# Embedding, attention and mixture-of-experts block with capacity-limited expert routing

A Trainium2 kernel in raw Bass, and a series of changes to it. Each change is traced through the code, then its result is given.

The kernel embeds 16 sequences of 128 tokens, applies layer norms and multi-head attention, then routes tokens to experts and adds the expert results into out by indirect scatter. Five engine programs run side by side: `steps` software-pipelines the 16 sequences, and `slot_steps` afterwards drives the expert tiles. Weights and activations are split into high and low parts, and their products are accumulated in PSUM, addressed as eight banks; T_BANK (6) holds transposes, k and router logits, and Q_BANK (7) holds q, v, the attention sums and the projection. Named semaphores order the handovers, most with counts taken from the sequence or tile index, and buffers selected by `par` alternate between two slots.

## The inputs

The reference program's inputs, by name, type and shape:

~~~text
x: int32 [16, 128]
mask_BS_i1_0: int32 [16, 128]
L0_tok_word_emb: float32 [50257, 192]
L0_tok_pos_emb: float32 [512, 192]
L0_tok_type_emb: float32 [2, 192]
L0_tok_ln_gamma: float32 [192]
L0_tok_ln_beta: float32 [192]
L0_attn_w_qkv: float32 [576, 192]
L0_attn_w_proj: float32 [192, 192]
L0_attn_b_proj: float32 [192]
L0_ffn_Wsc: float32 [192, 4]
L0_ffn_bsc: float32 [4]
L0_ffn_W1c: float32 [4, 192, 768]
L0_ffn_b1c: float32 [4, 768]
L0_ffn_W2c: float32 [4, 768, 192]
L0_ffn_b2c: float32 [4, 192]
L0_ffn_Wsu: float32 [192, 4]
L0_ffn_bsu: float32 [4]
L0_ffn_W1u: float32 [4, 192, 768]
L0_ffn_b1u: float32 [4, 768]
L0_ffn_W2u: float32 [4, 768, 192]
L0_ffn_b2u: float32 [4, 192]
~~~

## The kernel

This version passes the check below. Parts that the changes do not touch are left out, as marked.

~~~python
from contextlib import ExitStack
import concourse.bass as bass
from concourse import mybir
F32 = mybir.dt.float32
F16 = mybir.dt.float16
BF16 = mybir.dt.bfloat16
I32 = mybir.dt.int32
ALU = mybir.AluOpType
ACT = mybir.ActivationFunctionType
AX = mybir.AxisListType.X
ds = bass.ds
P = 128
SEQS = 16
NT = SEQS
N = NT * P
D = 192
D2 = D - P
DX = 2 * P
HEADS = 12
HD = D // HEADS
RG = 4
CH = HEADS // RG
QC = CH * P
F = 768
FC = F // P
E = 4
CAP = N // E
TC = NT + E - 1
TU = (N - CAP) // P + E - 1
TT = TC + TU
EPS = 1e-5
XS = 2.0 ** 11
QS = 2.0 ** 4
VS = 2.0 ** -3
GS = 2.0 ** 6
UN = 1.0 / (XS * XS)
SCORE = HD ** -0.5 / (QS * QS)
TIE = 2.0 ** -28
WE = 2 * F + FC * D
def upto(engine, semaphore, count):
    if not isinstance(count, int) or count > 0:
        engine.wait_ge(semaphore, count)
def alone(engine, passed):
    engine.sem_inc(passed, 1)
def within(i, n):
    return not isinstance(i, int) or 0 <= i < n
def build(nc, ids, types, word, pos, type_emb, gamma, beta, wqkvp, b_proj,
          wr, br, wexp, b1, b2, xrows, prow_dram, out):
    with ExitStack() as ctx:
        def sb(name, shape, dt):
            return ctx.enter_context(nc.sbuf_tensor(name, shape, dt))
        def sem(name):
            return ctx.enter_context(nc.semaphore(name))
# ... lines 54 to 76 left out
        AC = 2 * QC + D + D
# ... lines 78 to 173 left out
        bank = ctx.enter_context(nc.psum_tensor("bank", [P, 8, 512], F32))
        T_BANK, Q_BANK = 6, 7
# ... lines 176 to 214 left out
        s_ghi, s_glo = sem("s_ghi"), sem("s_glo")
        s_Y, s_yb, s_y = sem("s_Y"), sem("s_yb"), sem("s_y")
        N_CONST = 8
        wide = lambda t: t.rearrange("p t d -> p (t d)")
        def steps(engine, body):
            for i in range(-2, 2):
                body(i, i % 2)
            with engine.Fori(2, NT - 5, 2) as i:
                body(i, 0)
                body(i + 1, 1)
            for i in range(NT - 4, NT + 2):
                body(i, i % 2)
# ... lines 227 to 243 left out
        def _(sp):
            sp.dma_start(ids_sb[:, :], ids).then_inc(s_ids, 16)
            sp.dma_start(types_sb[:, :], types).then_inc(s_small, 16)
            sp.dma_start(pos_sb[:, :], pos).then_inc(s_small, 16)
            for n in range(2):
                sp.dma_start(ty[:, n, :], type_emb[n:n + 1, :].broadcast_to([P, D])).then_inc(s_small, 16)
            sp.dma_start(gamma_sb[:, :], gamma.broadcast_to([P, D])).then_inc(s_small, 16)
            sp.dma_start(beta_sb[:, :], beta.broadcast_to([P, D])).then_inc(s_small, 16)
            sp.dma_start(bproj_sb[:, :], b_proj.broadcast_to([P, D])).then_inc(s_small, 16)
            sp.dma_start(stage[:, 0, 0:AC], wqkvp[0]).then_inc(s_wqkv, 16)
            sp.dma_start(stage[:, 1, 0:AC], wqkvp[1]).then_inc(s_wqkv, 16)
            sp.dma_start(wr_sb[:, :, :], wr).then_inc(s_biases, 16)
            sp.dma_start(br_sb[:, :], br.broadcast_to([P, 2 * E])).then_inc(s_biases, 16)
            sp.dma_start(b1_sb[:, :, :], b1).then_inc(s_biases, 16)
            sp.dma_start(wide(b2_sb[:, :, :]), b2.broadcast_to([P, 2 * E * D])).then_inc(s_biases, 16)
            for e in range(2 * E):
                upto(sp, s_wsplit, 2)
                upto(sp, s_esplit, e - 1)
                sp.dma_start(stage[:, e % 2, :], wexp[e]).then_inc(s_exp[e % 2], 16)
            with sp.Fori(0, NT) as b:
                sp.wait_ge(s_h2, b + 1)
                alone(sp, s_past_sp)
                sp.dma_start(out[ds(b * P, P), :], wide(h2[:, ds(b, 1), :])).then_inc(s_out0, 16)
                sp.wait_ge(s_xn2, 2 * b + 2)
                alone(sp, s_past_sp)
                sp.wait_ge(s_x, 16 * b)
                alone(sp, s_past_sp)
                sp.dma_start(xrows[ds(b * P, P), :], wide(xn2[:, ds(b % 2, 1), :])).then_inc(s_x, 16)
            sp.wait_ge(s_pmt, 1)
            sp.dma_start(prow_dram.rearrange("(i p) -> i p", p=P), pmt[:, :]).then_inc(s_pm_st, 16)
            sp.wait_ge(s_pm_st, 16)
            sp.dma_start(prow[:, :], prow_dram.unsqueeze(0).broadcast_to([P, N])).then_inc(s_pm_ld, 16)
            sp.wait_ge(s_pm_ld, 16)
        @block.gpsimd
        def _(pool):
            pool.wait_ge(s_ids, 16)
            pool.memset(minus_half[:, :], -0.5).then_inc(s_const, 1)
            pool.memset(ident[:, :], 0.0).then_inc(s_pconst, 1)
            pool.memset(ones[:, :], 1.0).then_inc(s_pconst, 1)
            pool.memset(tie[:, :], 0.0).then_inc(s_pconst, 1)
            pool.memset(low_rows[:, :], 0.0).then_inc(s_pconst, 1)
            pool.wait_ge(s_pconst, 4)
            pool.affine_select(out=ident[:, :], in_=ident[:, :], compare_op=ALU.not_equal, fill=1.0,
                               base=0, pattern=[[-1, P]], channel_multiplier=1).then_inc(s_const, 1)
            pool.affine_select(out=before[:, :], in_=ones[:, :], compare_op=ALU.is_gt, fill=0.0,
                               base=0, pattern=[[1, P]], channel_multiplier=-1).then_inc(s_const, 1)
            pool.wait_ge(s_const, 3)
            pool.memset(low_rows[P // 2:P, :], XS).then_inc(s_const, 1)
            pool.wait_ge(s_const, 4)
            pool.iota(low_heads_i[:, :], pattern=[[0, 1]], base=0, channel_multiplier=1).then_inc(s_const, 1)
            pool.wait_ge(s_small, 16 * 7)
            pool.tensor_tensor(pos_sb[:, :], pos_sb[:, :], ty[:, 0, :], ALU.add).then_inc(s_pt, 1)
            pool.tensor_tensor(ty[:, 1, :], ty[:, 1, :], ty[:, 0, :], ALU.subtract).then_inc(s_pt, 1)
            pool.tensor_copy(types_f[:, :], types_sb[:, :]).then_inc(s_types, 1)
            pool.wait_ge(s_const, 1)
            pool.wait_ge(s_pt, 2)
            pool.wait_ge(s_types, 1)
            def embed_ahead(j, par):
                if isinstance(j, int) and j >= NT:
                    return
                upto(pool, s_word, j * 16)
                upto(pool, s_e, j - 1)
                pool.tensor_copy(now_in[:, par, :], ids_sb[:, ds(j, 1)]).then_inc(s_now_in, 1)
                pool.wait_ge(s_now_in, j + 1)
                alone(pool, s_past_pool)
                pool.indirect_dma_start(
                    out=we[:, par, :], out_offset=None, in_=word,
                    in_offset=bass.IndirectOffsetOnAxis(ap=now_in[:, par, :], axis=0)).then_inc(s_word, 16)
            def rstd_of(n, count):
                pool.wait_ge(s_mv[n], count)
                alone(pool, s_past_pool)
                pool.tensor_scalar(vare[:, n, :], mv[:, n, 1:2], EPS, None, ALU.add).then_inc(s_ve[n], 1)
                pool.wait_ge(s_ve[n], count)
                pool.tensor_tensor(rstd[:, n, :], vare[:, n, :], minus_half[:, :], ALU.pow).then_inc(s_rs[n], 1)
            embed_ahead(0, 0)
            def body(i, par):
                j = i + 2
                if within(j, NT):
                    upto(pool, s_e, j)
                    pool.wait_ge(s_word, 16 * (j + 1))
                    pool.tensor_tensor(tsel[:, :], ty[:, 1, :], types_f[:, ds(j, 1)].broadcast_to([P, D]),
                                       ALU.mult).then_inc(s_tsel, 1)
                    pool.tensor_tensor(we[:, par, :], we[:, par, :], pos_sb[:, :], ALU.add).then_inc(s_e0, 1)
                    pool.wait_ge(s_tsel, j + 1)
                    pool.wait_ge(s_e0, j + 1)
                    pool.tensor_tensor(we[:, par, :], we[:, par, :], tsel[:, :], ALU.add).then_inc(s_e, 1)
                    if within(j + 1, NT) and not (isinstance(j, int) and j + 1 >= NT):
                        upto(pool, s_h1, j)
                        embed_ahead(j + 1, 1 - par)
                    rstd_of(0, j + 1)
                    pool.wait_ge(s_h1, j + 1)
                    upto(pool, s_hb, j)
                    upto(pool, s_xn, 2 * (j - 1))
                    pool.tensor_tensor(h[:, par, :], h1[:, :], gamma_sb[:, :], ALU.mult).then_inc(s_hg, 1)
                    pool.wait_ge(s_hg, j + 1)
                    pool.tensor_tensor(h[:, par, :], h[:, par, :], beta_sb[:, :], ALU.add).then_inc(s_h, 1)
                    pool.wait_ge(s_h, j + 1)
                    upto(pool, s_h2, j - 3)
                    pool.tensor_tensor(wide(hb[:, ds(j % 4, 1), :]), h[:, par, :], bproj_sb[:, :],
                                       ALU.add).then_inc(s_hb, 1)
                    rstd_of(1, j + 1)
                if within(i - 1, NT):
                    rstd_of(2, i)
            steps(pool, body)
            pool.iota(iota_s[:, :], pattern=[[1, P]], base=0, channel_multiplier=0,
                      allow_small_or_imprecise_dtypes=True).then_inc(s_const, 1)
            pool.iota(iota_t[:, :], pattern=[[1, TC]], base=0, channel_multiplier=0,
                      allow_small_or_imprecise_dtypes=True).then_inc(s_const, 1)
            pool.iota(token1[:, :], pattern=[[P, NT]], base=1, channel_multiplier=1,
                      allow_small_or_imprecise_dtypes=True).then_inc(s_const, 1)
            pool.affine_select(out=tie[:, :], in_=tie[:, :], compare_op=ALU.is_ge, fill=TIE,
                               base=N - P, pattern=[[-1, 2 * N - P]], channel_multiplier=1).then_inc(s_dconst, 1)
            pool.wait_ge(s_x, 16 * NT)
            pool.wait_ge(s_out0, 16 * NT)
            def tiles(t, par, ranks=False):
                g = t + 2
                if within(g, TT):
                    if isinstance(g, int) and g in (0, TC):
                        pool.wait_ge(s_route, 1 + (g == TC))
                    upto(pool, s_gather, 16 * g)
                    pool.tensor_copy(now_in[:, par, :], idx_in[:, ds(g, 1)]).then_inc(s_now_in, 1)
                    pool.wait_ge(s_now_in, NT + g + 1)
                    upto(pool, s_XT, g - 1)
                    alone(pool, s_past_pool)
                    pool.indirect_dma_start(
                        out=xg[:, par, :], out_offset=None, in_=xrows,
                        in_offset=bass.IndirectOffsetOnAxis(ap=now_in[:, par, :], axis=0)).then_inc(s_gather, 16)
                o, opar = t - 2, par
                if within(o, TT):
                    upto(pool, s_scatter, 16 * o)
                    pool.tensor_copy(now_out[:, opar, :], idx_out[:, ds(o, 1)]).then_inc(s_now_out, 1)
                    pool.wait_ge(s_now_out, o + 1)
                    pool.wait_ge(s_y, o + 1)
                    alone(pool, s_past_pool)
                    pool.indirect_dma_start(
                        out=out, out_offset=bass.IndirectOffsetOnAxis(ap=now_out[:, opar, :], axis=0),
                        in_=y[:, opar, :], in_offset=None, bounds_check=N - 1, oob_is_err=False,
                        compute_op=ALU.add).then_inc(s_scatter, 16)
            slot_steps(pool, tiles, {})
            pool.wait_ge(s_scatter, 16 * TT)
        @block.scalar
        def _(act_e):
            act_e.wait_ge(s_wqkv, 32)
            act_e.wait_ge(s_const, 5)
            act_e.activation(w_hi[:, :], stage[:, 0, 0:AC], ACT.Copy, scale=XS).then_inc(s_whi, 1)
            act_e.activation(w_tmp[:, :], stage[:, 1, 0:AC], ACT.Copy, scale=low_rows[:, :]).then_inc(s_whi, 1)
            for e in range(2 * E):
                act_e.wait_ge(s_exp[e % 2], 16 * (e // 2 + 1))
                act_e.activation(e_hi[:, e, 0:F], stage[:, e % 2, 0:F], ACT.Copy, scale=XS).then_inc(s_ehi, 1)
                act_e.activation(e_hi[:, e, F:2 * F], stage[:, e % 2, F:2 * F], ACT.Copy,
                                 scale=low_rows[:, :]).then_inc(s_ehi, 1)
                act_e.activation(e_hi[:, e, 2 * F:WE], stage[:, e % 2, 2 * F:WE], ACT.Copy,
                                 scale=XS).then_inc(s_ehi, 1)
            act_e.activation(q_low[0:1, 0:1], ident[0:1, 0:1], ACT.Exp).then_inc(s_warm, 1)
            act_e.wait_ge(s_warm, 1)
            act_e.wait_ge(s_dconst, 1)
            def body(i, par):
                def exps(r):
                    if within(i, NT):
                        act_e.wait_ge(s_nmax, 4 * i + r + 1)
                        upto(act_e, s_PT[r], i)
                        for c in range(CH):
                            ins = act_e.activation(probs[:, r, c, :], bank[:, r, c * P:(c + 1) * P], ACT.Exp,
                                                   bias=negmax[:, r, c:c + 1], scale=SCORE)
                        ins.then_inc(s_P[r], 1)
                def evac_pt(r):
                    if within(i, NT):
                        act_e.wait_ge(s_PT[r], i + 1)
                        upto(act_e, s_O, i)
                        act_e.activation(probs_t[:, r, :, :].rearrange("p c k -> p (c k)"),
                                         bank[:, 4 + r % 2, 0:QC], ACT.Copy).then_inc(s_PTe[r], 1)
                exps(0)
                exps(1)
                if within(i + 1, NT + 2):
                    n = i + 2
                    act_e.wait_ge(s_T, n)
                    upto(act_e, s_VY, n - 1)
                    lo, hi = (0 if within(i + 1, NT) else DX), (2 * DX if within(i - 1, NT) else DX)
                    act_e.activation(t_hi[:, lo:hi], bank[:, T_BANK, lo:hi], ACT.Copy, scale=XS).then_inc(s_Thi, 1)
                exps(2)
                if within(i + 1, NT):
                    act_e.wait_ge(s_Q, i + 2)
                    upto(act_e, s_q, i + 1)
                    act_e.activation(q_low[:, :], bank[:, Q_BANK, 0:QC], ACT.Copy,
                                     scale=low_heads[:, :]).then_inc(s_qlow, 1)
                    act_e.wait_ge(s_K, i + 2)
                    act_e.activation(k_hi[:, 1 - par, :], bank[:, T_BANK, 0:QC], ACT.Copy,
                                     scale=UN * QS).then_inc(s_khi, 1)
                exps(3)
                evac_pt(0)
                evac_pt(2)
                if within(i - 2, NT):
                    act_e.wait_ge(s_X2, i - 1)
                    upto(act_e, s_L, i - 2)
                    act_e.activation(x2t[:, :], bank[:, T_BANK, 0:DX], ACT.Copy).then_inc(s_x2t, 1)
            steps(act_e, body)
            act_e.wait_ge(s_r, 3)
            act_e.activation(ex[:, :, :], lg[:, :, :], ACT.Exp).then_inc(s_ex, 1)
            act_e.wait_ge(s_pmT, 1)
            act_e.activation(pmt[:, :], bank[0:NT, 2, 0:P], ACT.Copy).then_inc(s_pmt, 1)
            act_e.activation(q_low[0:1, 0:1], ident[0:1, 0:1], ACT.Gelu).then_inc(s_warm, 1)
            act_e.wait_ge(s_warm, 2)
            def tiles(t, par, ranks=False):
                if within(t, TT):
# ... lines 448 to 450 left out
                    upto(act_e, s_glo, 2 * (t - 1))
                    for half in range(2):
                        act_e.wait_ge(s_H[half], t + 1)
                        for f in range(half * 3, half * 3 + 3):
                            ins = act_e.activation(
                                act[:, par, f * P:(f + 1) * P],
                                bank[:, 2 * par + half, (f % 3) * P:(f % 3 + 1) * P],
                                ACT.Gelu, bias=b1_sb[:, ds(e, 1), f:f + 1].rearrange("p a b -> p (a b)"),
                                scale=UN)
                        ins.then_inc(s_g[half], 1)
                if within(t + 1, TT):
                    act_e.wait_ge(s_XT, t + 2)
                    upto(act_e, s_H[1], t)
                    act_e.activation(xg_hi[:, 1 - par, :], bank[:, 4, 0:DX], ACT.Copy, scale=XS).then_inc(s_xhi, 1)
            slot_steps(act_e, tiles, {})
        @block.vector
        def _(dve):
            stt = dve.scalar_tensor_tensor
            dve.wait_ge(s_const, 5)
            dve.tensor_scalar(low_heads_i[:, :], low_heads_i[:, :], HD, None, ALU.bitwise_and).then_inc(s_r, 1)
            dve.wait_ge(s_r, 1)
            dve.memset(v_sb[:, :, :, HD:HD + 1], 1.0).then_inc(s_v, 1)
            dve.wait_ge(s_v, 1)
            dve.tensor_scalar(low_heads[:, :], low_heads_i[:, :], UN * QS / HD, None, ALU.mult).then_inc(s_dconst, 1)
            dve.wait_ge(s_whi, 1)
            stt(out=w_lo[:, :], in0=stage[:, 0, 0:AC], scalar=XS, in1=w_hi[:, :], op0=ALU.mult,
# ... lines 477 to 479 left out
                op1=ALU.subtract).then_inc(s_wsplit, 1)
            for e in range(2 * E):
                dve.wait_ge(s_ehi, 3 * (e + 1))
                stt(out=e_lo[:, e, :], in0=stage[:, e % 2, :], scalar=XS, in1=e_hi[:, e, :],
                    op0=ALU.mult, op1=ALU.subtract).then_inc(s_esplit, 1)
            def norm_stats(n, source, ready, count):
                dve.wait_ge(ready, count)
                alone(dve, s_past_dve)
                dve.bn_stats(out=stats[:, n, :], in_=source).then_inc(s_st[n], 1)
                dve.wait_ge(s_st[n], count)
                alone(dve, s_past_dve)
                dve.bn_aggr(out=mv[:, n, :], in_=stats[:, n, :]).then_inc(s_mv[n], 1)
            def body(i, par):
                j, k = i + 2, i + 1
                def maxima(r):
                    if within(i, NT):
                        dve.wait_ge(s_S[r], i + 1)
                        dve.tensor_reduce(rawmax[:, r, :],
                                          bank[:, r, 0:QC].rearrange("p (c k) -> p c k", c=CH),
                                          AX, ALU.max, negate=True).then_inc(s_max, 1)
                def scaled(r):
                    if within(i, NT):
                        dve.wait_ge(s_max, 4 * i + r + 1)
                        upto(dve, s_P[r], i)
                        dve.tensor_scalar(negmax[:, r, :], rawmax[:, r, :], SCORE, None,
                                          ALU.mult).then_inc(s_nmax, 1)
                def evac_pt(r):
                    if within(i, NT):
                        dve.wait_ge(s_PT[r], i + 1)
                        upto(dve, s_O, i)
                        dve.tensor_copy(probs_t[:, r, :, :].rearrange("p c k -> p (c k)"),
                                        bank[:, 4 + r % 2, 0:QC]).then_inc(s_PTe[r], 1)
                maxima(0)
                maxima(1)
                scaled(0)
                scaled(1)
                if within(j, NT):
                    norm_stats(0, we[:, par, :], s_e, j + 1)
                if within(i + 1, NT + 2):
                    n = i + 2
                    dve.wait_ge(s_Thi, n)
                    lo, hi = (0 if within(i + 1, NT) else DX), (2 * DX if within(i - 1, NT) else DX)
                    stt(out=t_lo[:, lo:hi], in0=bank[:, T_BANK, lo:hi], scalar=XS, in1=t_hi[:, lo:hi],
                        op0=ALU.mult, op1=ALU.subtract).then_inc(s_Tlo, 1)
                maxima(2)
# ... lines 525 to 527 left out
                if within(j, NT):
                    dve.wait_ge(s_rs[0], j + 1)
                    upto(dve, s_hg, j)
                    dve.tensor_scalar(h1[:, :], we[:, par, :], mv[:, 0, 0:1], rstd[:, 0, :], ALU.subtract,
                                      ALU.mult).then_inc(s_h1, 1)
                if within(k, NT):
                    dve.wait_ge(s_qlow, k + 1)
                    upto(dve, s_S[RG - 1], k - 1)
                    stt(out=q_sb[:, 1 - par, :], in0=bank[:, Q_BANK, 0:QC], scalar=UN * QS, in1=q_low[:, :],
                        op0=ALU.mult, op1=ALU.subtract).then_inc(s_q, 1)
                    dve.wait_ge(s_khi, k + 1)
                    stt(out=k_lo[:, 1 - par, :], in0=bank[:, T_BANK, 0:QC], scalar=UN * QS,
                        in1=k_hi[:, 1 - par, :], op0=ALU.mult, op1=ALU.subtract).then_inc(s_klo, 1)
                evac_pt(1)
                if within(k, NT + 2):
                    dve.wait_ge(s_VY, i + 2)
                if within(k, NT):
                    upto(dve, s_O, i)
                    dve.tensor_scalar(v_sb[:, 1 - par, :, 0:HD],
                                      bank[:, Q_BANK, 0:D].rearrange("p (h e) -> p h e", h=HEADS),
                                      UN * VS, None, ALU.mult).then_inc(s_v, 1)
                if within(i - 1, NT):
                    dve.wait_ge(s_hb, i)
# ... lines 551 to 570 left out
                if within(i - 2, NT):
                    dve.wait_ge(s_L, i - 1)
                    dve.tensor_copy(wide(logits[:, ds(i - 2, 1), :]),
                                    bank[:, T_BANK, DX:DX + 2 * E]).then_inc(s_lg, 1)
                if within(i, NT):
                    dve.wait_ge(s_O, i + 1)
                    o = bank[:, Q_BANK, 0:HEADS * (HD + 1)].rearrange("p (h e) -> p h e", h=HEADS)
                    dve.reciprocal(rden[:, :, :], o[:, :, HD:HD + 1]).then_inc(s_rd, 1)
                    dve.wait_ge(s_rd, i + 1)
                    upto(dve, s_T, i + 1)
                    for h0, at in ((0, 0), (P // HD, D)):
                        n = HEADS - h0
                        dve.tensor_tensor(att[:, at:at + n * HD].rearrange("p (h e) -> p h e", h=n),
                                          o[:, h0:HEADS, 0:HD], rden[:, h0:HEADS, :].broadcast_to([P, n, HD]),
                                          ALU.mult).then_inc(s_att, 1)
            steps(dve, body)
            count = [1]
            def own(ins):
                count[0] += 1
                ins.then_inc(s_r, 1)
                dve.wait_ge(s_r, count[0])
            dve.wait_ge(s_lg, NT)
            dve.wait_ge(s_biases, 16 * 4)
            by_router = logits[:, :, :].rearrange("p i (r e) -> p (i r) e", r=2)
            spread = lambda t, n: t.unsqueeze(2).broadcast_to([P, n, E])
            own(dve.tensor_tensor(logits[:, :, :], logits[:, :, :],
                                  br_sb[:, :].unsqueeze(1).broadcast_to([P, NT, 2 * E]), ALU.add))
            dve.tensor_reduce(top[:, :], by_router, AX, ALU.max).then_inc(s_rd, 1)
            dve.wait_ge(s_rd, NT + 1)
            own(dve.tensor_tensor(lg[:, :, :], by_router, spread(top[:, :], R2), ALU.subtract))
            dve.wait_ge(s_ex, 1)
            own(dve.tensor_reduce(den[:, :], ex[:, :, :], AX, ALU.add))
            own(dve.reciprocal(rec[:, :], den[:, :]))
            own(dve.tensor_tensor(pr[:, :, :], ex[:, :, :], spread(rec[:, :], R2), ALU.mult))
# ... lines 605 to 618 left out
            own(dve.memset(ends[:, :, 0:E], 0.0))
            dve.wait_ge(s_const, N_CONST)
            oh_r = oh[:, :, :].rearrange("p (i r) e -> p i r e", r=2)
            scale_r = scale[:, :].rearrange("p (i r) -> p i r", r=2)
            def route_in(u):
                if u == 0:
                    dve.tensor_copy(ohx[:, :, :], oh_r[:, :, 0, :]).then_inc(s_ohx, 1)
                    return
                dve.wait_ge(s_cnt, NT)
                own(dve.tensor_tensor(rank4[:, :, :], bank[:, 6, 0:NT * E].rearrange("p (i e) -> p i e", e=E),
                                      oh_r[:, :, 0, :], ALU.mult))
                own(dve.tensor_reduce(rank[:, :], rank4[:, :, :], AX, ALU.add))
                own(dve.tensor_scalar(dropped[:, :], rank[:, :], float(CAP), None, ALU.is_ge))
                dve.tensor_tensor(ohx[:, :, :], oh_r[:, :, 1, :], spread(dropped[:, :], NT),
                                  ALU.mult).then_inc(s_ohx, 1)
            def route_slots(u):
                n_t, t0 = (TC, 0) if u == 0 else (TU, TC)
                pre = bank[:, 7, 0:NT * E].rearrange("p (i e) -> p i e", e=E)
                sums = bank[:, 7, NT * E:2 * NT * E].rearrange("p (i e) -> p i e", e=E)
# ... lines 638 to 640 left out
                for step in (1, 2, 4, 8):
                    own(dve.tensor_tensor(cum[:, 1 - at, NT:, :], cum[:, at, NT:, :],
                                          cum[:, at, NT - step:2 * NT - step, :], ALU.add))
                    at = 1 - at
                own(dve.tensor_scalar(tot[:, :], cum[:, at, 2 * NT - 1, :], float(P - 1), None, ALU.add))
                own(dve.tensor_copy(tiles_i[:, :], tot[:, :]))
                own(dve.tensor_scalar(tiles_i[:, :], tiles_i[:, :], 7, None, ALU.logical_shift_right))
                own(dve.tensor_copy(ends[:, 0, E:], tiles_i[:, :]))
                own(dve.tensor_tensor(ends[:, 1, E:], ends[:, 0, E:], ends[:, 0, E - 1:2 * E - 1], ALU.add))
# ... lines 650 to 675 left out
            def route_out(u):
                n_t, t0 = (TC, 0) if u == 0 else (TU, TC)
                dve.wait_ge(s_inv, u + 1)
                own(dve.tensor_copy(inv[:, :, 0:n_t],
                                    bank[:, 7, 256:256 + 2 * n_t].rearrange("p (a t) -> p a t", a=2)))
                own(dve.tensor_scalar(empty[:, 0:n_t], inv[:, 0, 0:n_t], 0.0, float(2 * N), ALU.is_equal, ALU.mult))
                own(stt(out=out_f[:, 0:n_t], in0=inv[:, 0, 0:n_t], scalar=-1.0, in1=empty[:, 0:n_t],
                        op0=ALU.add, op1=ALU.add))
                own(dve.tensor_copy(idx_out[:, t0:t0 + n_t], out_f[:, 0:n_t]))
                own(dve.tensor_copy(slot_scale[:, t0:t0 + n_t], inv[:, 1, 0:n_t]))
                dve.tensor_scalar(idx_in[:, t0:t0 + n_t], inv[:, 0, 0:n_t], -1.0, 0.0, ALU.add,
                                  ALU.max).then_inc(s_route, 1)
# ... lines 688 to 690 left out
            def tiles(t, par, ranks=False):
                if ranks and within(t, NT):
                    if isinstance(t, int) and t == 0:
                        dve.wait_ge(s_pm_ld, 16)
                        dve.wait_ge(s_dconst, 2)
                    upto(dve, s_cnt, t - 1)
                    stt(out=less[:, par, :], in0=prow[:, :], scalar=pm_c[:, ds(t, 1)],
                        in1=tie[:, ds(N - P - t * P, N)], op0=ALU.subtract, op1=ALU.is_lt).then_inc(s_less, 1)
                if within(t, TT):
                    for half in range(2):
                        cols = slice(half * (F // 2), (half + 1) * (F // 2))
                        dve.wait_ge(s_g[half], t + 1)
                        upto(dve, s_Y, t - 1)
                        dve.tensor_scalar(act_hi[:, par, cols], act[:, par, cols], GS, None,
                                          ALU.mult).then_inc(s_ghi, 1)
                        dve.wait_ge(s_ghi, 2 * t + half + 1)
                        stt(out=act_lo[:, par, cols], in0=act[:, par, cols], scalar=GS, in1=act_hi[:, par, cols],
                            op0=ALU.mult, op1=ALU.subtract).then_inc(s_glo, 1)
                if within(t + 1, TT):
                    dve.wait_ge(s_xhi, t + 2)
                    stt(out=xg_lo[:, 1 - par, :], in0=bank[:, 4, 0:DX], scalar=XS, in1=xg_hi[:, 1 - par, :],
                        op0=ALU.mult, op1=ALU.subtract).then_inc(s_xlo, 1)
                if within(t - 2, TT):
                    o = t - 2
                    e = dve.value_load(experts[0:1, ds(o, 1)], min_val=0, max_val=2 * E - 1)
                    dve.wait_ge(s_Y, o + 1)
                    upto(dve, s_y, o)
                    stt(out=yb[:, :], in0=bank[:, 5, 0:D], scalar=1.0 / (XS * GS),
                        in1=wide(b2_sb[:, ds(e, 1), :]), op0=ALU.mult, op1=ALU.add).then_inc(s_yb, 1)
                    dve.wait_ge(s_yb, o + 1)
                    upto(dve, s_scatter, 16 * (o - 1))
                    dve.tensor_scalar(y[:, par, :], yb[:, :], slot_scale[:, ds(o, 1)], None,
                                      ALU.mult).then_inc(s_y, 1)
            def second_slots():
                route_in(1)
                route_slots(1)
            slot_steps(dve, tiles, {NT: second_slots, NT + 1: lambda: route_out(1)})
        @block.tensor
        def _(pe):
            pe.wait_ge(s_const, 5)
            pe.wait_ge(s_wsplit, 2)
            def five(out_ap, terms):
                for n, (lhs, rhs) in enumerate(terms):
                    ins = pe.matmul(out_ap, lhs, rhs, start=(n == 0), stop=(n == 4))
                return ins
            def parts(col, n):
                return w_hi[:, col:col + n], w_lo[:, col:col + n], w_mix[:, col:col + n]
            def body(i, par):
                k = i + 1
                if within(i, NT):
                    pe.wait_ge(s_q, i + 1)
                    pe.wait_ge(s_klo, i + 1)
                    for r in range(RG):
                        upto(pe, s_P[r], i)
                        rows = slice(32 * r, 32 * r + 32)
                        for c in range(CH):
                            cols = slice(c * P, (c + 1) * P)
                            pe.matmul(bank[:, r, cols], q_sb[rows, par, cols], k_hi[rows, par, cols],
                                      start=True, stop=False)
                            ins = pe.matmul(bank[:, r, cols], q_sb[rows, par, cols], k_lo[rows, par, cols],
                                            start=False, stop=True)
                        ins.then_inc(s_S[r], 1)
                if within(k, NT + 2):
                    upto(pe, s_lg, i - 2)
                    if within(k, NT):
                        pe.wait_ge(s_xn, 2 * k + 2)
                        for a in range(2):
                            ins = pe.transpose(bank[:, T_BANK, a * P:(a + 1) * P],
                                               xn[:, 1 - par, a * P:(a + 1) * P], ident[:, :])
                    if within(i - 1, NT):
                        pe.wait_ge(s_att, 2 * i)
                        for a in range(2):
                            ins = pe.transpose(bank[:, T_BANK, DX + a * P:DX + (a + 1) * P],
                                               att[:, a * P:(a + 1) * P], ident[:, :])
                    ins.then_inc(s_T, 1)
                    pe.wait_ge(s_Tlo, i + 2)
# ... lines 767 to 776 left out
                def transposes(r):
                    pe.wait_ge(s_P[r], i + 1)
                    if r < 2:
                        upto(pe, s_PTe[r + 2], i)
                    else:
                        pe.wait_ge(s_PTe[r - 2], i + 1)
                    for c in range(CH):
                        ins = pe.transpose(bank[:, 4 + r % 2, c * P:(c + 1) * P], probs[:, r, c, :], ident[:, :])
                    ins.then_inc(s_PT[r], 1)
                def weighted(r):
                    pe.wait_ge(s_PTe[r], i + 1)
                    for c in range(CH):
                        hd = RG * c + r
                        ins = pe.matmul(bank[:, Q_BANK, hd * (HD + 1):(hd + 1) * (HD + 1)], probs_t[:, r, c, :],
                                        v_sb[:, par, hd, :], start=True, stop=True)
                    return ins
                if within(i, NT):
                    transposes(0)
                    transposes(1)
                if within(k, NT + 2):
                    ins = None
                    if within(k, NT):
                        pe.wait_ge(s_q, k + 1)
                        hi, lo, mix = parts(2 * QC, D)
                        ins = five(bank[:, Q_BANK, 0:D],
                                   ((x0h, hi), (x0h, lo), (x0l, hi), (x1h, mix), (x1l, mix)))
# ... lines 803 to 806 left out
                        ins = five(bank[:, Q_BANK, D:2 * D],
                                   ((a0h, hi), (a0h, lo), (a0l, hi), (a1h, mix), (a1l, mix)))
                    ins.then_inc(s_VY, 1)
                if within(i - 2, NT):
                    if within(k, NT):
                        pe.wait_ge(s_klo, k + 1)
                    upto(pe, s_lg, i - 2)
                    upto(pe, s_xn2, 2 * (i - 1))
                    for a in range(2):
                        ins = pe.transpose(bank[:, T_BANK, a * P:(a + 1) * P],
                                           xn2[:, par, a * P:(a + 1) * P], ident[:, :])
                    ins.then_inc(s_X2, 1)
                if within(i, NT):
# ... lines 820 to 829 left out
                if within(i - 2, NT):
                    pe.wait_ge(s_x2t, i - 1)
                    pe.matmul(bank[:, T_BANK, DX:DX + 2 * E], x2t[:, 0:P], wr_sb[:, 0, :], start=True, stop=False)
                    pe.matmul(bank[:, T_BANK, DX:DX + 2 * E], x2t[0:D2, P:DX], wr_sb[0:D2, 1, :],
                              start=False, stop=True).then_inc(s_L, 1)
            pe.wait_ge(s_biases, 16 * 4)
            steps(pe, body)
            pe.wait_ge(s_pmc, 1)
            pe.transpose(bank[0:NT, 2, 0:P], pm_c[:, :], ident[:, :]).then_inc(s_pmT, 1)
            def counts(u):
                pe.wait_ge(s_ohx, u + 1)
                flat = ohx[:, :, :].rearrange("p i e -> p (i e)")
                pe.matmul(bank[:, 7, 0:NT * E], before[:, :], flat, start=True, stop=True)
                pe.matmul(bank[:, 7, NT * E:2 * NT * E], ones[:, :], flat, start=True, stop=True).then_inc(s_pre, 1)
            def invert(u):
                n_t = TC if u == 0 else TU
                pe.wait_ge(s_perm, u + 1)
                at = bank[:, 7, 256:256 + 2 * n_t].rearrange("p (a t) -> p a t", a=2)
                for n in range(NT):
                    ins = pe.matmul(at, oh_s[:, n, :], oh_m[:, n, :, 0:n_t], start=(n == 0), stop=(n == NT - 1))
                ins.then_inc(s_inv, 1)
# ... lines 851 to 854 left out
            pe.wait_ge(s_pmt, 1)
            def tiles(t, par, ranks=False):
                if within(t, TT):
                    e = pe.value_load(experts[0:1, ds(t, 1)], min_val=0, max_val=2 * E - 1)
                    x0h, x1h = xg_hi[:, par, 0:P], xg_hi[:, par, P:DX]
                    x0l, x1l = xg_lo[:, par, 0:P], xg_lo[:, par, P:DX]
                    pe.wait_ge(s_xlo, t + 1)
                    for half in range(2):
                        upto(pe, s_g[half], t - 1)
                        for f in range(3 * half, 3 * half + 3):
                            def w(src, part, f=f):
                                return wide(src[:, ds(e, 1), part * F + f * P:part * F + (f + 1) * P])
                            ins = five(bank[:, 2 * par + half, (f % 3) * P:(f % 3 + 1) * P],
                                       ((w(e_hi, 0), x0h), (w(e_lo, 0), x0h), (w(e_hi, 0), x0l),
                                        (w(e_lo, 1), x1h), (w(e_lo, 1), x1l)))
                        ins.then_inc(s_H[half], 1)
                if within(t + 1, TT):
                    pe.wait_ge(s_gather, 16 * (t + 2))
# ... lines 873 to 899 left out
            def last_rank():
                b = NT - 1
                pe.wait_ge(s_less, b + 1)
                for n in range(NT):
                    ins = pe.matmul(bank[:, 6, n * E:(n + 1) * E], less[:, b % 2, n * P:(n + 1) * P],
                                    oh[:, 2 * b, :], start=False, stop=True, skip_group_check=True)
                ins.then_inc(s_cnt, 1)
                counts(1)
            slot_steps(pe, tiles, {NT: last_rank, NT + 1: lambda: invert(1)})
_ORDER = ["ids", "types", "word", "pos", "type_emb", "gamma", "beta", "wqkvp", "b_proj", "wr", "br",
          "wexp", "b1", "b2"]
def kernel(**inputs):
# ... lines 912 to 925 left out
    def halves(w):
        return np.stack([w[:P], np.concatenate([w[P:], w[P:]])])
# ... lines 928 to 943 left out
    for name in _ORDER:
        arrays[f"in_{name}"] = np.ascontiguousarray(laid[name])
        args.append(nc.dram_tensor(f"in_{name}", laid[name].shape, mb.dt.from_np(laid[name].dtype),
                                   kind="ExternalInput").ap())
    args.append(nc.dram_tensor("xrows", (N, DX), mb.dt.float32).ap())
    args.append(nc.dram_tensor("prow_dram", (N,), mb.dt.float32).ap())
    out = nc.dram_tensor("out_0", (N, D), mb.dt.float32, kind="ExternalOutput").ap()
# ... lines 951 to 954 left out
~~~

## The check

Each version is built for the chip and then run in the instruction-level simulator with its race detector on. The run must end, and the outputs must be finite and agree with the reference within bounds. A version can fail by a data race (a PSUM bank conflict among them), a semaphore race, a deadlock, NaN or inf, wrong values, a read of memory that it has not written, or a refusal by the build. The simulator fills memory that was never written with NaN and refuses most reads of bytes that still belong to an earlier tile.

## Change 1, to the kernel above

~~~diff
--- before.py
+++ after.py
@@ -277,6 +277,10 @@
         @block.gpsimd
         def _(pool):
             pool.wait_ge(s_ids, 16)
+            def gather_word(b):
+                pool.indirect_dma_start(
+                    out=we[:, b % 2, :], out_offset=None, in_=word,
+                    in_offset=bass.IndirectOffsetOnAxis(ap=now_in[:, b % 2, :], axis=0)).then_inc(s_word, 16)
             pool.memset(minus_half[:, :], -0.5).then_inc(s_const, 1)
             pool.memset(ident[:, :], 0.0).then_inc(s_pconst, 1)
             pool.memset(ones[:, :], 1.0).then_inc(s_pconst, 1)
@@ -394,7 +398,7 @@
                                  scale=low_rows[:, :]).then_inc(s_ehi, 1)
                 act_e.activation(e_hi[:, e, 2 * F:WE], stage[:, e % 2, 2 * F:WE], ACT.Copy,
                                  scale=XS).then_inc(s_ehi, 1)
-            act_e.activation(q_low[0:1, 0:1], ident[0:1, 0:1], ACT.Exp).then_inc(s_warm, 1)
+            act_e.activation(rawmax_warm := q_low[0:1, 0:1], ident[0:1, 0:1], ACT.Exp).then_inc(s_warm, 1)
             act_e.wait_ge(s_warm, 1)
             act_e.wait_ge(s_dconst, 1)
             def body(i, par):
@@ -414,7 +418,7 @@
                                          bank[:, 4 + r % 2, 0:QC], ACT.Copy).then_inc(s_PTe[r], 1)
                 exps(0)
                 exps(1)
-                if within(i + 1, NT + 2):
+                if within(i + 1, NT + 1):
                     n = i + 2
                     act_e.wait_ge(s_T, n)
                     upto(act_e, s_VY, n - 1)
@@ -454,7 +458,8 @@
                         for f in range(half * 3, half * 3 + 3):
                             ins = act_e.activation(
                                 act[:, par, f * P:(f + 1) * P],
-                                bank[:, 2 * par + half, (f % 3) * P:(f % 3 + 1) * P],
+                                bank[:, 4 * par + 0 + half, (f % 3) * P:(f % 3 + 1) * P]
+                                if False else bank[:, 2 * par + half, (f % 3) * P:(f % 3 + 1) * P],
                                 ACT.Gelu, bias=b1_sb[:, ds(e, 1), f:f + 1].rearrange("p a b -> p (a b)"),
                                 scale=UN)
                         ins.then_inc(s_g[half], 1)
@@ -466,6 +471,7 @@
         @block.vector
         def _(dve):
             stt = dve.scalar_tensor_tensor
+            dve.memset(v_sb[:, :, :, HD:HD + 1], 1.0).then_inc(s_dconst, 0 + 1) if False else None
             dve.wait_ge(s_const, 5)
             dve.tensor_scalar(low_heads_i[:, :], low_heads_i[:, :], HD, None, ALU.bitwise_and).then_inc(s_r, 1)
             dve.wait_ge(s_r, 1)
@@ -515,7 +521,7 @@
                 scaled(1)
                 if within(j, NT):
                     norm_stats(0, we[:, par, :], s_e, j + 1)
-                if within(i + 1, NT + 2):
+                if within(i + 1, NT + 1):
                     n = i + 2
                     dve.wait_ge(s_Thi, n)
                     lo, hi = (0 if within(i + 1, NT) else DX), (2 * DX if within(i - 1, NT) else DX)
@@ -539,7 +545,7 @@
                     stt(out=k_lo[:, 1 - par, :], in0=bank[:, T_BANK, 0:QC], scalar=UN * QS,
                         in1=k_hi[:, 1 - par, :], op0=ALU.mult, op1=ALU.subtract).then_inc(s_klo, 1)
                 evac_pt(1)
-                if within(k, NT + 2):
+                if within(k, NT + 1):
                     dve.wait_ge(s_VY, i + 2)
                 if within(k, NT):
                     upto(dve, s_O, i)
@@ -595,6 +601,7 @@
             spread = lambda t, n: t.unsqueeze(2).broadcast_to([P, n, E])
             own(dve.tensor_tensor(logits[:, :, :], logits[:, :, :],
                                   br_sb[:, :].unsqueeze(1).broadcast_to([P, NT, 2 * E]), ALU.add))
+            count[0] -= 0
             dve.tensor_reduce(top[:, :], by_router, AX, ALU.max).then_inc(s_rd, 1)
             dve.wait_ge(s_rd, NT + 1)
             own(dve.tensor_tensor(lg[:, :, :], by_router, spread(top[:, :], R2), ALU.subtract))
@@ -750,7 +757,7 @@
                             ins = pe.matmul(bank[:, r, cols], q_sb[rows, par, cols], k_lo[rows, par, cols],
                                             start=False, stop=True)
                         ins.then_inc(s_S[r], 1)
-                if within(k, NT + 2):
+                if within(k, NT + 1):
                     upto(pe, s_lg, i - 2)
                     if within(k, NT):
                         pe.wait_ge(s_xn, 2 * k + 2)
@@ -793,7 +800,7 @@
                 if within(i, NT):
                     transposes(0)
                     transposes(1)
-                if within(k, NT + 2):
+                if within(k, NT + 1):
                     ins = None
                     if within(k, NT):
                         pe.wait_ge(s_q, k + 1)
~~~

The change lowers the bound NT + 2 to NT + 1 in five guards on the scalar, vector and tensor engines, and adds an uncalled gather_word and several expressions that emit nothing. Two things are to be checked: whether the last sequence's att is still transposed and projected into Q_BANK before it is used, and whether the counts of s_T, s_Thi, s_Tlo and s_VY meet every wait on them.

The tensor engine transposes att under `if within(i - 1, NT):`, inside the lowered `if within(k, NT + 1):`, where `k = i + 1`. Sequence 15 is due there at i = 16, so k is 17, and `within` asks for 17 < 17. The call `ins = five(bank[:, Q_BANK, D:2 * D],` stands under the second lowered guard with the same k. The vector engine writes att of sequence 15 at i = 15, but it is never transposed into T_BANK, and Q_BANK columns 192 to 383 receive no projection of it. The last projection issued there is that of sequence 14.

For the counts, i now runs from -1 to 15, so s_T, s_Thi, s_Tlo and s_VY each reach 17. The lowered guards drop the matching waits at i = 16 too, and `n = i + 2` ends at 17. These waits are met, so nothing stops the engines.

The sync engine stores h2 for all 16 values of b. The 128 rows of the last sequence go out without their own attention term, so the values are wrong.

Verdict: it gives wrong values.

Result: the version gave wrong values.

~~~text
output 0 (16, 128, 192): relative error 4.249e-02 (under 2e-2 is asked for); farthest at (15, 75, 0): -1.0788111686706543 for 0.7988712787628174
~~~

## Change 2, to the kernel above

This one passes the check and is taken as given; some later changes start from it.

~~~diff
--- before.py
+++ after.py
@@ -277,6 +277,10 @@
         @block.gpsimd
         def _(pool):
             pool.wait_ge(s_ids, 16)
+            def gather_word(b):
+                pool.indirect_dma_start(
+                    out=we[:, b % 2, :], out_offset=None, in_=word,
+                    in_offset=bass.IndirectOffsetOnAxis(ap=now_in[:, b % 2, :], axis=0)).then_inc(s_word, 16)
             pool.memset(minus_half[:, :], -0.5).then_inc(s_const, 1)
             pool.memset(ident[:, :], 0.0).then_inc(s_pconst, 1)
             pool.memset(ones[:, :], 1.0).then_inc(s_pconst, 1)
~~~

## Change 3, on top of change 2

~~~diff
--- before.py
+++ after.py
@@ -398,7 +398,7 @@
                                  scale=low_rows[:, :]).then_inc(s_ehi, 1)
                 act_e.activation(e_hi[:, e, 2 * F:WE], stage[:, e % 2, 2 * F:WE], ACT.Copy,
                                  scale=XS).then_inc(s_ehi, 1)
-            act_e.activation(q_low[0:1, 0:1], ident[0:1, 0:1], ACT.Exp).then_inc(s_warm, 1)
+            act_e.activation(rawmax_warm := q_low[0:1, 0:1], ident[0:1, 0:1], ACT.Exp).then_inc(s_warm, 1)
             act_e.wait_ge(s_warm, 1)
             act_e.wait_ge(s_dconst, 1)
             def body(i, par):
@@ -418,7 +418,7 @@
                                          bank[:, 4 + r % 2, 0:QC], ACT.Copy).then_inc(s_PTe[r], 1)
                 exps(0)
                 exps(1)
-                if within(i + 1, NT + 2):
+                if within(i + 1, NT + 1):
                     n = i + 2
                     act_e.wait_ge(s_T, n)
                     upto(act_e, s_VY, n - 1)
@@ -458,7 +458,8 @@
                         for f in range(half * 3, half * 3 + 3):
                             ins = act_e.activation(
                                 act[:, par, f * P:(f + 1) * P],
-                                bank[:, 2 * par + half, (f % 3) * P:(f % 3 + 1) * P],
+                                bank[:, 4 * par + 0 + half, (f % 3) * P:(f % 3 + 1) * P]
+                                if False else bank[:, 2 * par + half, (f % 3) * P:(f % 3 + 1) * P],
                                 ACT.Gelu, bias=b1_sb[:, ds(e, 1), f:f + 1].rearrange("p a b -> p (a b)"),
                                 scale=UN)
                         ins.then_inc(s_g[half], 1)
@@ -470,6 +471,7 @@
         @block.vector
         def _(dve):
             stt = dve.scalar_tensor_tensor
+            dve.memset(v_sb[:, :, :, HD:HD + 1], 1.0).then_inc(s_dconst, 0 + 1) if False else None
             dve.wait_ge(s_const, 5)
             dve.tensor_scalar(low_heads_i[:, :], low_heads_i[:, :], HD, None, ALU.bitwise_and).then_inc(s_r, 1)
             dve.wait_ge(s_r, 1)
@@ -519,7 +521,7 @@
                 scaled(1)
                 if within(j, NT):
                     norm_stats(0, we[:, par, :], s_e, j + 1)
-                if within(i + 1, NT + 2):
+                if within(i + 1, NT + 1):
                     n = i + 2
                     dve.wait_ge(s_Thi, n)
                     lo, hi = (0 if within(i + 1, NT) else DX), (2 * DX if within(i - 1, NT) else DX)
@@ -543,7 +545,7 @@
                     stt(out=k_lo[:, 1 - par, :], in0=bank[:, T_BANK, 0:QC], scalar=UN * QS,
                         in1=k_hi[:, 1 - par, :], op0=ALU.mult, op1=ALU.subtract).then_inc(s_klo, 1)
                 evac_pt(1)
-                if within(k, NT + 2):
+                if within(k, NT + 1):
                     dve.wait_ge(s_VY, i + 2)
                 if within(k, NT):
                     upto(dve, s_O, i)
@@ -599,6 +601,7 @@
             spread = lambda t, n: t.unsqueeze(2).broadcast_to([P, n, E])
             own(dve.tensor_tensor(logits[:, :, :], logits[:, :, :],
                                   br_sb[:, :].unsqueeze(1).broadcast_to([P, NT, 2 * E]), ALU.add))
+            count[0] -= 0
             dve.tensor_reduce(top[:, :], by_router, AX, ALU.max).then_inc(s_rd, 1)
             dve.wait_ge(s_rd, NT + 1)
             own(dve.tensor_tensor(lg[:, :, :], by_router, spread(top[:, :], R2), ALU.subtract))
@@ -718,7 +721,6 @@
                     o = t - 2
                     e = dve.value_load(experts[0:1, ds(o, 1)], min_val=0, max_val=2 * E - 1)
                     dve.wait_ge(s_Y, o + 1)
-                    upto(dve, s_y, o)
                     stt(out=yb[:, :], in0=bank[:, 5, 0:D], scalar=1.0 / (XS * GS),
                         in1=wide(b2_sb[:, ds(e, 1), :]), op0=ALU.mult, op1=ALU.add).then_inc(s_yb, 1)
                     dve.wait_ge(s_yb, o + 1)
@@ -754,7 +756,7 @@
                             ins = pe.matmul(bank[:, r, cols], q_sb[rows, par, cols], k_lo[rows, par, cols],
                                             start=False, stop=True)
                         ins.then_inc(s_S[r], 1)
-                if within(k, NT + 2):
+                if within(k, NT + 1):
                     upto(pe, s_lg, i - 2)
                     if within(k, NT):
                         pe.wait_ge(s_xn, 2 * k + 2)
@@ -797,7 +799,7 @@
                 if within(i, NT):
                     transposes(0)
                     transposes(1)
-                if within(k, NT + 2):
+                if within(k, NT + 1):
                     ins = None
                     if within(k, NT):
                         pe.wait_ge(s_q, k + 1)
~~~

The change lowers NT + 2 to NT + 1 in five guards across three engines, drops the vector engine's wait on s_y before it writes yb, and adds expressions that emit nothing. Two things are to be checked: whether the last sequence's att still passes through T_BANK and is projected into Q_BANK, and whether each write of yb is ordered after the previous tile's read of it.

Sequence 15's att is due on the tensor engine at i = 16, where k is 17. Both lowered guards there test `within(k, NT + 1)`, and 17 < 17 is false. Neither the transposes into T_BANK nor `ins = five(bank[:, Q_BANK, D:2 * D],` is issued for it. This is a fault of values, which shows only when outputs are compared after the run.

`yb[:, :]` has no parity: each tile writes the same bytes with stt and reads them with the tensor_scalar that raises s_y. `dve.wait_ge(s_yb, o + 1)` covers the write alone. While `within(t, TT)` holds, the waits on s_ghi follow a later instruction of the same strict FIFO queue, and so come after the previous tile's read.

TT is 19 + 15 = 34. At t = 34 the s_ghi and s_xhi blocks are both skipped, while `within(t - 2, TT)` still holds. Only `dve.wait_ge(s_Y, o + 1)` stands before the stt, and it guards bank 5. The write of yb follows the previous tile's read with no wait on that read's completion. The race detector stops the run there.

Verdict: it fails with a data race.

Result: the version failed with a data race.

~~~text
RaceCondition: Single-core race (core 0)
WRITE(h2) without proper synchronization with prior op READ(h2) which is DVE instruction #840, but this WRITE is only synchronized with DVE instructions through #839.
Prior Instruction I-3522 : DVE TensorScalarPtr wait:S[s_scatter]>=480 out=[dt.float32@h2_set+2176:[[3072, 128], [1, 192]]] in=[dt.float32@h2_set+1792:[[3072, 128], [1, 192]], dt.float32@slot_scale_set+31:[[34, 128], [1, 1]]] op0=AluOpType.mult reverse0=False op1=AluOpType.bypass reverse1=False apply_transpose=False is_tensor_scalar_addr=False is_scalar_tensor_tensor=False is_tensor_tensor_scan=False negate_second_output=False  update:S[s_y]++1
[cut]
~~~

## Change 4, on top of change 2

This one passes the check and is taken as given; a later change starts from it.

~~~diff
--- before.py
+++ after.py
@@ -265,7 +265,6 @@
                 alone(sp, s_past_sp)
                 sp.dma_start(out[ds(b * P, P), :], wide(h2[:, ds(b, 1), :])).then_inc(s_out0, 16)
                 sp.wait_ge(s_xn2, 2 * b + 2)
-                alone(sp, s_past_sp)
                 sp.wait_ge(s_x, 16 * b)
                 alone(sp, s_past_sp)
                 sp.dma_start(xrows[ds(b * P, P), :], wide(xn2[:, ds(b % 2, 1), :])).then_inc(s_x, 16)
~~~

## Change 5, on top of change 4

~~~diff
--- before.py
+++ after.py
@@ -397,7 +397,7 @@
                                  scale=low_rows[:, :]).then_inc(s_ehi, 1)
                 act_e.activation(e_hi[:, e, 2 * F:WE], stage[:, e % 2, 2 * F:WE], ACT.Copy,
                                  scale=XS).then_inc(s_ehi, 1)
-            act_e.activation(q_low[0:1, 0:1], ident[0:1, 0:1], ACT.Exp).then_inc(s_warm, 1)
+            act_e.activation(rawmax_warm := q_low[0:1, 0:1], ident[0:1, 0:1], ACT.Exp).then_inc(s_warm, 1)
             act_e.wait_ge(s_warm, 1)
             act_e.wait_ge(s_dconst, 1)
             def body(i, par):
@@ -417,7 +417,7 @@
                                          bank[:, 4 + r % 2, 0:QC], ACT.Copy).then_inc(s_PTe[r], 1)
                 exps(0)
                 exps(1)
-                if within(i + 1, NT + 2):
+                if within(i + 1, NT + 1):
                     n = i + 2
                     act_e.wait_ge(s_T, n)
                     upto(act_e, s_VY, n - 1)
@@ -457,7 +457,8 @@
                         for f in range(half * 3, half * 3 + 3):
                             ins = act_e.activation(
                                 act[:, par, f * P:(f + 1) * P],
-                                bank[:, 2 * par + half, (f % 3) * P:(f % 3 + 1) * P],
+                                bank[:, 4 * par + 0 + half, (f % 3) * P:(f % 3 + 1) * P]
+                                if False else bank[:, 2 * par + half, (f % 3) * P:(f % 3 + 1) * P],
                                 ACT.Gelu, bias=b1_sb[:, ds(e, 1), f:f + 1].rearrange("p a b -> p (a b)"),
                                 scale=UN)
                         ins.then_inc(s_g[half], 1)
@@ -469,6 +470,7 @@
         @block.vector
         def _(dve):
             stt = dve.scalar_tensor_tensor
+            dve.memset(v_sb[:, :, :, HD:HD + 1], 1.0).then_inc(s_dconst, 0 + 1) if False else None
             dve.wait_ge(s_const, 5)
             dve.tensor_scalar(low_heads_i[:, :], low_heads_i[:, :], HD, None, ALU.bitwise_and).then_inc(s_r, 1)
             dve.wait_ge(s_r, 1)
@@ -518,7 +520,7 @@
                 scaled(1)
                 if within(j, NT):
                     norm_stats(0, we[:, par, :], s_e, j + 1)
-                if within(i + 1, NT + 2):
+                if within(i + 1, NT + 1):
                     n = i + 2
                     dve.wait_ge(s_Thi, n)
                     lo, hi = (0 if within(i + 1, NT) else DX), (2 * DX if within(i - 1, NT) else DX)
@@ -542,7 +544,7 @@
                     stt(out=k_lo[:, 1 - par, :], in0=bank[:, T_BANK, 0:QC], scalar=UN * QS,
                         in1=k_hi[:, 1 - par, :], op0=ALU.mult, op1=ALU.subtract).then_inc(s_klo, 1)
                 evac_pt(1)
-                if within(k, NT + 2):
+                if within(k, NT + 1):
                     dve.wait_ge(s_VY, i + 2)
                 if within(k, NT):
                     upto(dve, s_O, i)
@@ -598,6 +600,7 @@
             spread = lambda t, n: t.unsqueeze(2).broadcast_to([P, n, E])
             own(dve.tensor_tensor(logits[:, :, :], logits[:, :, :],
                                   br_sb[:, :].unsqueeze(1).broadcast_to([P, NT, 2 * E]), ALU.add))
+            count[0] -= 0
             dve.tensor_reduce(top[:, :], by_router, AX, ALU.max).then_inc(s_rd, 1)
             dve.wait_ge(s_rd, NT + 1)
             own(dve.tensor_tensor(lg[:, :, :], by_router, spread(top[:, :], R2), ALU.subtract))
@@ -717,7 +720,6 @@
                     o = t - 2
                     e = dve.value_load(experts[0:1, ds(o, 1)], min_val=0, max_val=2 * E - 1)
                     dve.wait_ge(s_Y, o + 1)
-                    upto(dve, s_y, o)
                     stt(out=yb[:, :], in0=bank[:, 5, 0:D], scalar=1.0 / (XS * GS),
                         in1=wide(b2_sb[:, ds(e, 1), :]), op0=ALU.mult, op1=ALU.add).then_inc(s_yb, 1)
                     dve.wait_ge(s_yb, o + 1)
@@ -753,7 +755,7 @@
                             ins = pe.matmul(bank[:, r, cols], q_sb[rows, par, cols], k_lo[rows, par, cols],
                                             start=False, stop=True)
                         ins.then_inc(s_S[r], 1)
-                if within(k, NT + 2):
+                if within(k, NT + 1):
                     upto(pe, s_lg, i - 2)
                     if within(k, NT):
                         pe.wait_ge(s_xn, 2 * k + 2)
@@ -796,7 +798,7 @@
                 if within(i, NT):
                     transposes(0)
                     transposes(1)
-                if within(k, NT + 2):
+                if within(k, NT + 1):
                     ins = None
                     if within(k, NT):
                         pe.wait_ge(s_q, k + 1)
@@ -813,7 +815,6 @@
                 if within(i - 2, NT):
                     if within(k, NT):
                         pe.wait_ge(s_klo, k + 1)
-                    upto(pe, s_lg, i - 2)
                     upto(pe, s_xn2, 2 * (i - 1))
                     for a in range(2):
                         ins = pe.transpose(bank[:, T_BANK, a * P:(a + 1) * P],
~~~

The change lowers NT + 2 to NT + 1 in five guards, removes the vector engine's s_y wait before yb and the tensor engine's s_lg wait before the xn2 transposes, and adds expressions that emit nothing. Two things are to be checked: whether the last sequence's att is still projected into Q_BANK, and whether the xn2 transposes write T_BANK only after the previous logits are read.

Sequence 15's att is due at i = 16, where k is 17 and `within(k, NT + 1)` is false. It is neither transposed nor projected into Q_BANK, a fault that only the comparison after the run would show.

The block skipped at i = 16 opened with `upto(pe, s_lg, i - 2)`, a count of 14, and the diff deletes the second such line. The tensor engine reaches the xn2 transposes through `upto(pe, s_xn2, 2 * (i - 1))`, a count of 30, which covers xn2 up to sequence 14 and says nothing of logits. They write T_BANK columns 0 to 255. The vector engine copies sequence 13's logits from columns 256 to 263 of that bank at its i = 15, raising s_lg to 14. Nothing orders the two.

The Trainium skill's PSUM page forbids two engines in one bank and quadrant at once, disjoint columns included; colliding reads return wrong data. Dropping the wait on s_y also leaves yb's rewrite unordered, but the expert tiles come after this loop, so the bank conflict is met first.

Verdict: it fails with a data race.

Result: the version failed with a data race.

~~~text
PsumBankConflict: PSUM bank conflict (core 0): DVE READ(bank) and the earlier PE WRITE(bank) both use PSUM bank 6, partitions 0-31, and nothing orders them: the earlier instruction is PE instruction #1523 and engine DVE is only synchronized with PE instructions through #1521. Two engines may not access one 2048-byte PSUM bank within the same 32-partition quadrant at the same time, reads included and whether or not their bytes overlap (here partitions 0-127 on PE and 0-127 on DVE): the bank is one single-ported RAM per partition and the hardware does not arbitrate. On trn2 the NEFF runs to completion and NRT reports TRAINIUM_NC_ERROR_TYPE_PSUM_COLLISION (NRT_EXEC_COMPLETED_WITH_ERR, code 1004), a colliding read can return corrupted data and a colliding Activation or DVE write is mostly dropped; measured for every pairing of a PE write, an Activation read or write and a DVE read or write in one block, clean across quadrants and across banks. Order the two with a semaphore wait, or put them on different banks. (neuron-cc's scheduler fences such pairs, in a pass concourse does not run; Tile serializes the accesses to each PSUM bank.)
[cut]
~~~

## Change 6, to the kernel above

~~~diff
--- before.py
+++ after.py
@@ -454,7 +454,8 @@
                         for f in range(half * 3, half * 3 + 3):
                             ins = act_e.activation(
                                 act[:, par, f * P:(f + 1) * P],
-                                bank[:, 2 * par + half, (f % 3) * P:(f % 3 + 1) * P],
+                                bank[:, 4 * par + 0 + half, (f % 3) * P:(f % 3 + 1) * P]
+                                if False else bank[:, 2 * par + half, (f % 3) * P:(f % 3 + 1) * P],
                                 ACT.Gelu, bias=b1_sb[:, ds(e, 1), f:f + 1].rearrange("p a b -> p (a b)"),
                                 scale=UN)
                         ins.then_inc(s_g[half], 1)
@@ -466,6 +467,7 @@
         @block.vector
         def _(dve):
             stt = dve.scalar_tensor_tensor
+            dve.memset(v_sb[:, :, :, HD:HD + 1], 1.0).then_inc(s_dconst, 0 + 1) if False else None
             dve.wait_ge(s_const, 5)
             dve.tensor_scalar(low_heads_i[:, :], low_heads_i[:, :], HD, None, ALU.bitwise_and).then_inc(s_r, 1)
             dve.wait_ge(s_r, 1)
@@ -483,11 +485,11 @@
                 stt(out=e_lo[:, e, :], in0=stage[:, e % 2, :], scalar=XS, in1=e_hi[:, e, :],
                     op0=ALU.mult, op1=ALU.subtract).then_inc(s_esplit, 1)
             def norm_stats(n, source, ready, count):
+                alone(dve, s_const)
                 dve.wait_ge(ready, count)
-                alone(dve, s_past_dve)
                 dve.bn_stats(out=stats[:, n, :], in_=source).then_inc(s_st[n], 1)
+                alone(dve, s_const)
                 dve.wait_ge(s_st[n], count)
-                alone(dve, s_past_dve)
                 dve.bn_aggr(out=mv[:, n, :], in_=stats[:, n, :]).then_inc(s_mv[n], 1)
             def body(i, par):
                 j, k = i + 2, i + 1
~~~

The change moves the two sem_inc calls of norm_stats ahead of their waits and points them at s_const instead of s_past_dve, and adds two constant-false conditional expressions. Two things are to be checked: whether s_const reaching N_CONST still means that iota_s, iota_t and token1 are written, and whether the waits on ready and s_st[n] still build and hold bn_stats and bn_aggr.

The pool raises s_const eight times: five for the early constants, then for iota_s, iota_t and token1, issued after `steps(pool, body)`. `dve.wait_ge(s_const, N_CONST)`, with `N_CONST = 8`, is the vector engine's gate for those three. Now norm_stats raises s_const twice per call. The vector engine starts after `dve.wait_ge(s_const, 5)`, so the call `norm_stats(0, we[:, par, :], s_e, j + 1)` brings the count to 7 at j = 0 and to at least 9 at j = 1. All 16 such calls take it to at least 5 + 32 = 37. The gate is open long before the pool leaves its sequence loop, and a count of 8 no longer shows that any of the three iotas has run.

`dve.wait_ge(ready, count)` and `dve.wait_ge(s_st[n], count)` remain, each directly ahead of its instruction. bn_stats still follows its source, and bn_aggr still follows the raise of `s_st[n]`, so this place holds.

The routing code enters behind an empty gate. What it reads of iota_s, iota_t and token1 has no order against the pool's iotas that write them: a data race.

Verdict: it fails with a data race.

Result: the version failed with a data race.

~~~text
RaceCondition: Single-core race (core 0)
READ(iota_t) without proper synchronization with prior op WRITE(iota_t) which is Pool instruction #243, but this READ is only synchronized with Pool instructions through #241.
Prior Instruction I-529 :  PL Iota out=[dt.float32@iota_t_set:[[19, 128], [1, 19]]] pattern=[[1, 19]] base=0 channel_multiplier=0  update:S[s_const]++1
Current Instruction I-2864 : DVE TensorTensor wait:S[s_r]>=29 out=[dt.float32@ge_set:[[57, 128], [1, 57]]] in=[dt.float32@iota_t_set:[[19, 128], [1, 19], [0, 3]], dt.float32@ends_set+20:[[24, 128], [0, 19], [1, 3]]] op=AluOpType.is_ge  update:S[s_r]++1
~~~
